# Latent cross-attention, causal rotary self-attention and gated experts, in four blocks

A Trainium2 kernel in raw Bass, and a series of changes to it. Each change is traced through the code, then its result is given.

The kernel runs four blocks in turn: weight and latent preparation, cross-attention over 16 batches, a causal rotary attention block over 8 row tiles, and a gated expert layer. Float32 operands are split into a high and a low float32r part, and `split_pair` sums three of the four products in PSUM. In `block_2` every compute engine walks the same `stages` list, in which each stage name has a lag, so one step holds stages of several row tiles. Most tile buffers there have two slots, chosen by `t % 2`. Order between engines there comes from explicit semaphore counts, and `Chain` orders dependent instructions on one engine.

## The inputs

The reference program's inputs, by name, type and shape:

~~~text
x: float32 [16, 64, 256]
ctx_1024: float32 [16, 1601, 256]
mask_BxS2_bk0: bool [16, 1601]
L0_xattn_g1: float32 [256]
L0_xattn_b1: float32 [256]
L0_xattn_g2: float32 [256]
L0_xattn_b2: float32 [256]
L0_xattn_Wq: float32 [256, 1024]
L0_xattn_Wkv: float32 [256, 2048]
L0_xattn_Wout: float32 [1024, 256]
L0_attn_W_q: float32 [256, 256]
L0_attn_b_q: float32 [256]
L0_attn_W_k: float32 [256, 256]
L0_attn_b_k: float32 [256]
L0_attn_W_v: float32 [256, 256]
L0_attn_b_v: float32 [256]
L0_attn_W_o: float32 [256, 256]
L0_attn_b_o: float32 [256]
L0_ffn_w1: float32 [4, 256, 1024]
L0_ffn_b1: float32 [4, 1024]
L0_ffn_w2: float32 [4, 1024, 256]
L0_ffn_b2: float32 [4, 256]
L0_ffn_wr: float32 [256, 4]
L0_ffn_br: float32 [4]
~~~

## The kernel

This version passes the check below. Parts that the changes do not touch are left out, as marked.

~~~python
from contextlib import ExitStack
import numpy as np
import concourse.bass as bass
from concourse import mybir
ALU = mybir.AluOpType
ACT = mybir.ActivationFunctionType
AX = mybir.AxisListType
F32 = mybir.dt.float32
F32R = mybir.dt.float32r
BF16 = mybir.dt.bfloat16
U8 = mybir.dt.uint8
P = 128
B, L, D = 16, 64, 256
N = 1601
KD = D // P
HX, DX = 16, 64
PAIRS = HX // 2
INNER = HX * DX
ROWS = B * L
RT = ROWS // P
CH = 13
KEYS = CH * P
LAST = N - 1
CPP = 12
TAIL = CPP * P
QTR = KEYS // 4
NEG = -3.0e38
EPS = 1e-5
GROUPS = [(0, 4), (4, 8), (8, 12), (12, 13)]
STAT = [*range(1, CH + 1), 0]
HL3 = ((0, 0), (0, 1), (1, 0))
X_UNITS = (0, 0, 0, 3, 3, 2, 2, 2, 2, 0, 0, 0, 0)
Y_UNITS = (2, 2, 2, 2, 2, 1, 1, 1, 0, 0, 0, 0, 0)
# ... lines 34 to 93 left out
def unit_events(i, j, first):
    ev = [("A", i, j)]
    if j == 0 and i < PAIRS - 1:
        ev += [("Q", i + 1)]
    if j == 1 and i > first:
        ev += [("P", i - 1)]
    if j == 3:
        ev += [("E", i)]
    return ev
def t_uses(ev):
    return [e for e in ev if e[0] in "YTQ"]
K_BANK = ((0, 1), (2, 3), (2, 3), (3, 3))
X_FIRST, X_MID, X_END = plan_x(True, False, True), plan_x(True, True, True), plan_x(False, True, False) + [("Y", 1)]
X_LAST = plan_x(True, True, False)
Y_FIRST, Y_MID, Y_LAST = plan_y(False, True), plan_y(True, True), plan_y(True, False)
USE0 = {e: n for n, e in enumerate(t_uses(X_FIRST + Y_FIRST))}
USE = {e: n for n, e in enumerate(t_uses(X_MID + Y_MID))}
NUSE0, NUSE = len(USE0), len(USE)
USE_END = {e: n for n, e in enumerate(t_uses(X_END))}
assert NUSE % 2 == 0
class Batch:
    def __init__(self, off, turn=None):
        self.off, self.turn = off, turn
    def lin(self, k, c):
        n = self.off * k + c
        return n if self.turn is None else self.turn * k + n
    def use(self, e):
        if self.turn is None and self.off == 0:
            return USE0[e]
        return self.lin(NUSE, NUSE0 - NUSE + (USE_END if self.off == B else USE)[e])
    def bank(self, e):
        if self.turn is None and self.off == 0:
            return USE0[e] % 2
        return (NUSE0 + (USE_END if self.off == B else USE)[e]) % 2
    def least(self, k, c):
        return self.off * k + c
def wait(eng, sem, batch, k, c):
    assert batch.turn is None or batch.least(k, c) > 0
    if batch.least(k, c) > 0:
        eng.wait_ge(sem, batch.lin(k, c))
def apart(ins, sem):
    return ins.wait_op(sem, 1, "sem-ge")
def periods(eng, step):
    step(Batch(0), X_FIRST, Y_FIRST)
    step(Batch(1), X_MID, Y_MID)
    with eng.Fori(0, B - 3) as turn:
        step(Batch(2, turn), X_MID, Y_MID)
    step(Batch(B - 1), X_LAST, Y_LAST)
    step(Batch(B), X_END, [])
def value_bank(h, c):
    slot = (c + h) % 3
    mine = 13 * h + c
    for m in range(mine - 1, mine - 14, -1):
        hh, cc = (m // 13) % 2, m % 13
        if (cc + hh) % 3 == slot:
            return slot, m + 1
def split_pair(pe, out, weights, moving, first, last):
    for n, (a, b) in enumerate(HL3):
        mm = pe.matmul(out, weights(a), moving(b), start=first and n == 0, stop=last and n == 2)
    return mm
class Context:
    NPOOL = 25
    def __init__(self, nc, ins, lat_scratch, q_scratch, W, ctx):
        def sb(name, shape, dt):
            return ctx.enter_context(nc.sbuf_tensor(name, shape, dt))
        def sem(name):
            return ctx.enter_context(nc.semaphore(name))
        self.W, self.rows, self.mask = W, ins["ctx"], ins["mask"]
        self.lat_scratch, self.q_scratch = lat_scratch, q_scratch
        self.raw = sb("raw", [P, CH + 1, D], F32)
        self.mask8 = sb("mask8", [P, N], U8)
        self.xn0 = sb("xn0", [P, D], F32)
        self.stats = sb("stats", [P, CH + 1, 6], F32)
        self.small = sb("small", [P, 7, CH + 1], F32)
        self.shift = sb("shift", [P, CH + 1], F32)
        self.rstd = sb("rstd", [P, CH + 1], F32)
        self.rows_in = [sem(f"rows_in{g}") for g in range(5)]
        self.q_in = sem("q_in")
        self.mask_in = sem("mask_in")
        self.stat_done = sem("stat_done")
        self.rstd_done = sem("rstd_done")
        self.norm_done = sem("norm_done")
        self.pool_step = sem("pool_step")
        self.keys_done = sem("keys_done")
        self.mask_done = sem("mask_done")
        self.qblk_high = sem("qblk_high")
        self.qblk_done = sem("qblk_done")
        self.t_full = sem("t_full")
        self.k_full = sem("k_full")
        self.score_out = sem("score_out")
        self.val_done = sem("val_done")
# ... lines 185 to 194 left out
    def load_centre(self, sp, n, index):
        wait(sp, self.keys_done, n, 4, 0)
        wait(sp, self.k_full, n, 8, 0)
        sp.dma_start(self.raw[:, 13, :], self.rows[index, LAST, :].partition_broadcast(P)).then_inc(self.rows_in[4], 16)
    def moments(self, dve, n, g):
        wait(dve, self.rows_in[g], n, 32 if g == 3 else 16, 32 if g == 3 else 16)
        for c in range(*GROUPS[g]) if g < 4 else [13]:
            dve.bn_stats(self.stats[:, STAT[c], :], self.raw[:, c, :]).then_inc(self.stat_done, 1)
    def q_block_low(self, dve, n, queries):
        W = self.W
        for h in range(2):
            s = slice(h * L, h * L + L)
            wait(dve, self.qblk_high, n, 2, h + 1)
            dve.tensor_tensor(W["qblk"][s, :, 1, s], queries[s, :, :], W["qblk"][s, :, 0, s].bitcast(F32), ALU.subtract
                              ).then_inc(self.qblk_done, 1)
    def normalise(self, act, n, *chunks):
        wait(act, self.rstd_done, n, 2, 1 if chunks[-1] < 8 else 2)
        for c in chunks:
            s = slice(L, P) if c == 12 else slice(0, P)
            m = STAT[c]
            act.activation(self.raw[s, c, :], self.raw[s, c, :], ACT.Identity, bias=self.shift[s, m:m + 1],
                           scale=self.rstd[s, m:m + 1]).then_inc(self.norm_done, 1)
    def q_block_high(self, act, n, queries):
        for h in range(2):
            s = slice(h * L, h * L + L)
            act.activation(self.W["qblk"][s, :, 0, s], queries[s, :, :], ACT.Copy).then_inc(self.qblk_high, 1)
    def mask_bias(self, pool, n):
        bias, mask8 = self.W["bias"], self.mask8
        wait(pool, self.mask_in, n, 16, 16)
        wait(pool, self.score_out, n, 32, 0)
        apart(pool.tensor_scalar(bias[:, 0:TAIL], mask8[:, 0:TAIL], -NEG, NEG, ALU.mult, ALU.add), self.mask_in
              ).then_inc(self.mask_done, 1)
        pool.tensor_scalar(bias[:, TAIL + L:KEYS + 1], mask8[:, TAIL:N], -NEG, NEG, ALU.mult, ALU.add
                           ).then_inc(self.mask_done, 1)
    def prepare(self, pool, n):
        W, raw, xn0 = self.W, self.raw, self.xn0
        k = [0]
        def link(ins):
            k[0] += 1
            ins.then_inc(self.pool_step, 1)
            pool.wait_ge(self.pool_step, n.lin(self.NPOOL, k[0]))
        def deviations(part, cols):
# ... lines 237 to 248 left out
            link(pool.tensor_tensor(self.rstd[:, cols], var, W["neghalf"][:, cols], ALU.pow))
            pool.tensor_tensor(self.shift[:, cols], self.rstd[:, cols], negmean, ALU.mult).then_inc(self.rstd_done, 1)
        def centre(g):
            wait(pool, self.norm_done, n, 14, 4 * g + 5)
            rows = raw[:, 4 * g:4 * g + 4, :]
            link(pool.tensor_tensor(rows, rows, raw[:, 13:14, :].to_broadcast([P, 4, D]), ALU.subtract))
            pool.tensor_tensor(rows, rows, W["g1"][:, :].unsqueeze(1).to_broadcast([P, 4, D]), ALU.mult
                               ).then_inc(self.keys_done, 1)
# ... lines 257 to 271 left out
        link(pool.tensor_tensor(raw[L:P, 12, :], raw[L:P, 12, :], W["g1"][L:P, :], ALU.mult))
        pool.tensor_tensor(raw[0:L, 12, :], raw[0:L, 12, :], xn0[0:L, :], ALU.subtract).then_inc(self.keys_done, 1)
        wait(pool, self.keys_done, n, 4, 4)
        assert k[0] == self.NPOOL
def block_0(nc, ins, F, W, ctx):
    def sb(name, shape, dt):
        return ctx.enter_context(nc.sbuf_tensor(name, shape, dt))
    def sem(name):
        return ctx.enter_context(nc.semaphore(name))
# ... lines 281 to 295 left out
    bank = [ctx.enter_context(nc.psum_tensor(f"bank0_{n}", [P, 512], F32)) for n in range(4)]
# ... lines 297 to 322 left out
    def _(sp):
        sp.dma_start(x[:, :, :], ins["x"].rearrange("(t p) d -> p t d", p=P)).then_inc(x_in, 16)
        sp.dma_start(g2[:, :], ins["g2"].partition_broadcast(P)).then_inc(g2_in, 16)
        sp.dma_start(b2[:, :], ins["b2x"].partition_broadcast(P)).then_inc(g2_in, 16)
        sp.dma_start(wraw[:, 0, :].rearrange("p (k n) -> p k n", k=KD), ins["wq"].rearrange("(k p) n -> p k n", p=P)
                     ).then_inc(w_in[0], 16)
# ... lines 329 to 331 left out
        sp.dma_start(W["g1"][:, :], ins["g1"].partition_broadcast(P)).then_inc(g1_in, 16)
        sp.dma_start(W["b1"][:, :], ins["b1x"].partition_broadcast(P)).then_inc(g1_in, 16)
        sp.dma_start(F.mask8[:, :], F.mask[0, :].partition_broadcast(P)).then_inc(F.mask_in, 16)
        sp.dma_start(wraw[:, 1, :].rearrange("p (k n) -> p k n", k=PAIRS), ins["wkT"].rearrange("(k p) n -> p k n", p=P)
# ... lines 336 to 348 left out
    def _(pool):
        chain = [0]
        def link(ins):
            chain[0] += 1
            ins.then_inc(pool0, 1)
            pool.wait_ge(pool0, chain[0])
# ... lines 355 to 365 left out
        link(pool.tensor_tensor(rstd2[:, :], var2[:, :], W["neghalf"][:, 0:RT], ALU.pow))
        pool.tensor_tensor(rboth[:, :], rstd1[:, :], rstd2[:, :], ALU.mult).then_inc(rboth_done, 1)
        pool.wait_ge(wh_done, 1)
        for k in range(KD):
# ... lines 370 to 376 left out
    def _(dve):
# ... lines 378 to 384 left out
        for t in range(RT):
            dve.wait_ge(mv_done, t + 1)
            dve.scalar_tensor_tensor(out=lat[:, t, :], in0=x[:, t, :], scalar=mv[:, t, 0:1], in1=g2[:, :],
                                     op0=ALU.subtract, op1=ALU.mult).then_inc(scaled, 1)
        dve.wait_ge(rboth_done, 1)
        for t in range(RT):
            dve.wait_ge(scaled, t + 1)
            dve.scalar_tensor_tensor(out=lat[:, t, :], in0=lat[:, t, :], scalar=rboth[:, t:t + 1], in1=b2[:, :],
                                     op0=ALU.mult, op1=ALU.add).then_inc(lat_done, 1)
        for n in range(4):
            dve.wait_ge(high_done, n + 1)
# ... lines 396 to 402 left out
        for n in (1, 2):
            src, to = splits[n]
            dve.wait_ge(wh_done, n + 1)
            dve.tensor_tensor(to[:, :, 1, :], src, to[:, :, 0, :].bitcast(F32), ALU.subtract).then_inc(wl_done, 1)
    @block.scalar
    def _(act):
# ... lines 409 to 455 left out
def block_1(nc, F, y_scratch, shared, ctx):
    W = shared
    def sb(name, shape, dt):
        return ctx.enter_context(nc.sbuf_tensor(name, shape, dt))
    def ps(name):
        return ctx.enter_context(nc.psum_tensor(name, [P, 512], F32))
    def sem(name):
        return ctx.enter_context(nc.semaphore(name))
# ... lines 464 to 500 left out
        def load_q_mask(n, index):
            wait(sp, mask_done, n, 2, 0)
            wait(sp, qblk_done, n, 2, 0)
            sp.dma_start(q32[:, :, :], F.q_scratch[index]).then_inc(q_in, 16)
            sp.dma_start(F.mask8[:, :], F.mask[index, :].partition_broadcast(P)).then_inc(mask_in, 16)
        def store_y(b, h, e, index):
            sp.wait_ge(t_done, b.use(e) + 1)
            sp.dma_start(y_scratch[index, :, 4 * h:4 * h + 4, :], ystage[:, h, :, :]).then_inc(y_out[h], 16)
# ... lines 509 to 527 left out
    def _(pool):
        def step(b, x, y):
            if ("Q", 0) in x and b.off > 0:
                F.mask_bias(pool, b)
            if ("B",) in y:
                F.prepare(pool, Batch(b.off + 1, b.turn))
        periods(pool, step)
    @block.scalar
    def _(act):
        def half(b, events):
            for e in events:
# ... lines 539 to 546 left out
                if kind == "T":
                    when, c = e[1:]
                    slot, need = value_bank(min(when, 1), c)
                    wait(act, pv_done, b, 26, need - (26 if when == 1 else 0))
                    act.activation(probT[:, slot, 0, :], bank[:, :], ACT.Copy).then_inc(t_high, 1)
                if kind == "Q":
# ... lines 553 to 555 left out
                if kind == "K":
                    k, g = e[1:]
                    a, z = GROUPS[g]
                    bank, at = s_bank[K_BANK[g][k]], 2 * P * k if g == 3 else 0
                    wait(act, k_full, b, 8, 8 if g == 3 else 2 * g + k + 1)
                    wait(act, score_out, b, 32, 0)
                    if g == 3:
# ... lines 563 to 590 left out
    def _(dve):
        def half(b, events):
            for e in events:
# ... lines 594 to 601 left out
                if kind == "T":
                    slot, _ = value_bank(min(e[1], 1), e[2])
                    dve.tensor_tensor(probT[:, slot, 1, :], bank[:, :], probT[:, slot, 0, :].bitcast(F32),
                                      ALU.subtract).then_inc(t_done, 1)
                if kind == "Q":
                    dve.tensor_tensor(qkT[:, e[1] % 2, :, 1, :], bank[:, 0:KD * P].rearrange("p (k x) -> p k x", k=KD),
                                      qkT[:, e[1] % 2, :, 0, :].bitcast(F32), ALU.subtract).then_inc(t_done, 1)
                if kind == "K":
                    k, g = e[1:]
                    a, z = GROUPS[g]
                    bank, at = s_bank[K_BANK[g][k]], 2 * P * k if g == 3 else 0
                    wait(dve, k_high, b, 8, 8 if g == 3 else 2 * g + k + 1)
                    dve.tensor_tensor(keyT[:, k, 1, a * P:z * P], bank[:, at:at + (z - a) * P],
                                      keyT[:, k, 0, a * P:z * P].bitcast(F32), ALU.subtract).then_inc(k_done, 1)
                if kind == "A":
                    i, j = e[1:]
# ... lines 618 to 631 left out
                if kind == "P":
# ... lines 633 to 635 left out
                    wait(dve, rsum_done, b, 8, i + 1)
                    dve.tensor_scalar(prob[:, i, :], prob[:, i, :], rsum[:, i:i + 1], None, ALU.mult).then_inc(prob_done, 1)
                if kind == "O":
                    h = e[1]
# ... lines 640 to 661 left out
    def _(pe):
        ident = W["ident"]
        def half(b, events):
            for e in events:
# ... lines 666 to 697 left out
                if kind == "K":
# ... lines 699 to 704 left out
                    if g >= 2:
                        wait(pe, k_done, b, 8, 3 + k if g == 2 else 6)
                    for c in range(a, z):
                        mm = pe.transpose(bank[:, at + (c - a) * P:at + (c - a + 1) * P], raw[:, c, k * P:(k + 1) * P],
# ... lines 709 to 715 left out
                if kind == "A":
# ... lines 717 to 719 left out
                    if i == 0:
                        wait(pe, k_done, b, 8, 2 * j + 2)
                    wait(pe, score_out, b, 32, 4 * i + j - 3)
                    for k in range(KD):
# ... lines 724 to 742 left out
def constants(nc, ctx):
    return {"ident": ctx.enter_context(nc.sbuf_tensor("ident", [P, P], F32)),
            "neghalf": ctx.enter_context(nc.sbuf_tensor("neghalf", [P, 16], F32))}
def shared(nc, ctx):
    def sb(name, shape, dt):
        return ctx.enter_context(nc.sbuf_tensor(name, shape, dt))
    return {
        "g1": sb("g1", [P, D], F32),
        "b1": sb("b1", [P, D], F32),
        "bias": sb("bias", [P, KEYS + 1], BF16),
        "qblk": sb("qblk", [P, PAIRS, 2, P], F32R),
        "wk": sb("wk", [P, PAIRS, 2, D], F32R),
        "wv": sb("wv", [P, KD, 2, INNER], F32R),
    }
def block_2(nc, ins, y_scratch, x2, xn2T, W, ctx):
    def sb(name, shape, dt):
        return ctx.enter_context(nc.sbuf_tensor(name, shape, dt))
    def sem(name):
        return ctx.enter_context(nc.semaphore(name))
    H, DH = 16, D // 16
# ... lines 763 to 785 left out
    qT = sb("qT", [P, 2, 4, P], F32)
    kblk = sb("kblk", [P, 2, 2, 2, 8, L], F32)
    sc = sb("sc", [P, 2, H, L], F32)
    mx = sb("mx", [P, 2, H], F32)
    sm = sb("sm", [P, 2, H], F32)
    rsm = sb("rsm", [P, 2, H], F32)
    pt = sb("pt", [P, 2, PAIRS, P], F32)
    att = sb("att", [P, 2, D], F32)
    attT = sb("attT", [P, 2, KD, 2, P], F32R)
    xn2 = sb("xn2", [P, 2, D], F32)
    st = sb("st2", [P, 2, 2, 6], F32)
    mv = sb("mv2", [P, 2, 2, 2], F32)
    ve = sb("ve2", [P, 2, 2], F32)
    rstd = sb("rstd2", [P, 2, 2], F32)
    bank = [ctx.enter_context(nc.psum_tensor(f"bank2_{n}", [P, 512], F32)) for n in range(8)]
    w_in = [sem(f"w2_in{n}") for n in range(4)]
    c_in = sem("c2_in")
    x_in = sem("x2_in")
    y_in = [sem(f"y2_in{n}") for n in range(2)]
    wh_done, wol_done, wl_done = sem("w2_high"), sem("wout_low"), sem("w2_low")
    y0_low = sem("y0_low")
    k_first = sem("k_first")
    pool_mask = sem("pool_mask")
    names = ("y_high y_low x1_full x1_done a_stat a_rstd xn_done xnT_full xnT_high xnT_low qk_full v_full qk_biased v_masked "
             "rot_cs rot_done v_done x1b_done r_full qT_done k_done s_full s_max s_exp sum_done p_full p_out pv_full att_done "
             "attT_full attT_high attT_low o_full x2_done d_stat d_rstd xn2_done xn2T_full xn2T_high xn2T_low").split()
    S = {n: sem(n) for n in names}
    own = {n: sem(f"own_{n}") for n in ("dve", "pool")}
    def stages(run):
        for s in range(-2, RT + 4):
            for name, lag in (("d3n", 4), ("a1", 0), ("d3", 4), ("a2n", 0), ("c1", 2), ("d1", 3), ("b1", 1), ("c1m", 2),
                              ("a2", 0), ("d2", 3), ("b1v", 1), ("c2", 2), ("b2", 1), ("c3", 2), ("a0", -2)):
                if 0 <= s - lag < RT:
                    run(name, s - lag)
    def twice(ap):
        return ap.rearrange("p (a l) -> p a l", l=L).unsqueeze(2).to_broadcast([P, 2 * KD, 2, L])
    def doubled(ap):
        return ap.rearrange("p k (b u l) -> p (k b) u l", b=2, u=2)
    def key_blocks(eng, z, t, j, done):
        eng.wait_ge(S["qT_done"], t + 1)
        if t >= 2:
            eng.wait_ge(S["s_full"], t - 1)
        for b in range(2):
            src = qT[:, z, 2 + j, b * L:b * L + L]
            eng.tensor_tensor(kblk[:, z, j, b, :, :], src.unsqueeze(1).to_broadcast([P, 8, L]),
                              headmask[:, :].unsqueeze(2).to_broadcast([P, 8, L]), ALU.mult).then_inc(done, 1)
    def y_low(eng, t):
        eng.wait_ge(S["y_high"], t + 1)
        eng.tensor_tensor(ysplit[:, t % 2, 1, :, :, :], yraw[:, t % 2, :, :, :].rearrange("p b a l -> p a b l"),
                          ysplit[:, t % 2, 0, :, :, :].bitcast(F32), ALU.subtract
                          ).then_inc(y0_low if t == 0 else S["y_low"], 1)
    def wait_y_low(eng, t):
        if t == 0:
            eng.wait_ge(y0_low, 1)
        else:
            eng.wait_ge(S["y_low"], t)
    class Chain:
        def __init__(self, eng, sem_):
            self.eng, self.sem, self.n = eng, sem_, 0
        def __call__(self, ins):
            self.n += 1
            ins.then_inc(self.sem, 1)
            self.eng.wait_ge(self.sem, self.n)
    weights = []
    at = 0
    for name, to, k in (("wout", wout, PAIRS), ("wqk", wqk, KD), ("wvs", wv, KD), ("wos", wo, KD)):
        n = to.shape[-1]
        weights.append((name, wtmp[:, at:at + k * n].rearrange("p (k n) -> p k n", k=k), to))
        at += k * n
    block = ctx.enter_context(nc.Block())
    @block.sync
    def _(sp):
        def load_weight(n):
            name, tmp, _ = weights[n]
            sp.dma_start(tmp, ins[name].rearrange("(k p) n -> p k n", p=P)).then_inc(w_in[n], 16)
        def load_y(rt):
            if rt >= 2:
                wait_y_low(sp, rt - 2)
            sp.dma_start(yraw[:, rt % 2, :, :, :].rearrange("p b a l -> p b (a l)"),
                         y_scratch[2 * rt:2 * rt + 2].rearrange("b p a l -> p b (a l)")).then_inc(y_in[rt % 2], 16)
        load_weight(0)
        load_y(0)
        load_weight(1)
        load_weight(2)
        load_y(1)
        sp.dma_start(xin[:, :, :], ins["x"].rearrange("(t p) d -> p t d", p=P)).then_inc(x_in, 16)
        for to, name in ((bqk, "bqk"), (bv, "bv"), (bo, "bo")):
            sp.dma_start(to[:, :], ins[name].partition_broadcast(P)).then_inc(c_in, 16)
        sp.dma_start(rot[:, :, :], ins["rot"]).then_inc(c_in, 16)
        for to, name in ((causal, "causal"), (headmask, "headmask"), (vmask, "vmask")):
            sp.dma_start(to[:, :], ins[name]).then_inc(c_in, 16)
        load_weight(3)
        for rt in range(2, RT):
            load_y(rt)
    @block.scalar
    def _(act):
        def high_weight(n):
            _, tmp, to = weights[n]
            act.wait_ge(w_in[n], 16)
            act.activation(to[:, :, 0, :], tmp, ACT.Copy).then_inc(wh_done, 1)
        high_weight(0)
        def run(name, t):
            z = t % 2
            if name == "a0":
                act.wait_ge(y_in[z], 16 * (t // 2 + 1))
                if t >= 2:
                    act.wait_ge(S["x1_full"], t - 1)
                act.activation(ysplit[:, z, 0, :, :, :], yraw[:, z, :, :, :].rearrange("p b a l -> p a b l"), ACT.Copy
                               ).then_inc(S["y_high"], 1)
                if t == 0:
                    for n in (1, 2, 3):
                        high_weight(n)
            if name == "a2":
                act.wait_ge(S["xnT_full"], t + 1)
                if t >= 2:
                    act.wait_ge(S["v_full"], t - 1)
                act.activation(doubled(xnT[:, z, 0, :, :]), twice(bank[1][:, 0:D]), ACT.Copy
                               ).then_inc(S["xnT_high"], 1)
            if name == "b2":
                act.wait_ge(S["r_full"], t + 1)
                if t >= 2:
                    act.wait_ge(S["s_full"], t - 1)
                    act.wait_ge(S["k_done"], 2 * t - 2)
                    act.wait_ge(k_first, 2 * t - 2)
                act.activation(qT[:, z, :, :], bank[2][:, :].rearrange("p (k x) -> p k x", k=4), ACT.Copy
                               ).then_inc(S["qT_done"], 1)
            if name == "c1m":
                act.wait_ge(S["s_max"], t + 1)
                act.activation(sc[:, z, :, :], sc[:, z, :, :], ACT.Exp, scale=DH ** -0.5).then_inc(S["s_exp"], 1)
            if name == "c2":
                for r in range(2):
                    act.wait_ge(S["p_full"], 2 * t + r + 1)
                    if t >= 2:
                        act.wait_ge(S["pv_full"], t - 1)
                    act.activation(pt[:, z, 4 * r:4 * r + 4, :], bank[(6, 4)[r]][:, :].rearrange("p (a x) -> p a x", a=4),
                                   ACT.Copy).then_inc(S["p_out"], 1)
            if name == "d1":
                act.wait_ge(S["attT_full"], t + 1)
                if t >= 2:
                    act.wait_ge(S["o_full"], t - 1)
                act.activation(attT[:, z, :, 0, :], bank[7][:, 0:D].rearrange("p (k x) -> p k x", k=KD), ACT.Copy
                               ).then_inc(S["attT_high"], 1)
            if name == "d3":
                act.wait_ge(S["xn2T_full"], t + 1)
                act.activation(xn2T[:, :, 0, t * P:(t + 1) * P], bank[7][:, 0:D].rearrange("p (k x) -> p k x", k=KD),
                               ACT.Copy).then_inc(S["xn2T_high"], 1)
        stages(run)
    @block.gpsimd
    def _(pool):
        link = Chain(pool, own["pool"])
        for n in (1, 2, 3):
            _, tmp, to = weights[n]
            pool.wait_ge(wh_done, n + 1)
            pool.tensor_tensor(to[:, :, 1, :], tmp, to[:, :, 0, :].bitcast(F32), ALU.subtract).then_inc(wl_done, 1)
        pool.wait_ge(c_in, 16 * 7)
        pool.tensor_tensor(bv[:, :], bv[:, :], vmask[:, :], ALU.mult).then_inc(pool_mask, 1)
        pool.wait_ge(pool_mask, 1)
        def moments(chain, z, t, stat, done):
            pool.wait_ge(S[stat], t + 1)
            link(pool.tensor_scalar(ve[:, chain, z:z + 1], mv[:, chain, z, 1:2], 1.0, EPS, ALU.mult, ALU.add))
            pool.tensor_tensor(rstd[:, chain, z:z + 1], ve[:, chain, z:z + 1], W["neghalf"][:, 0:1], ALU.pow
                               ).then_inc(S[done], 1)
        def run(name, t):
            z = t % 2
            if name == "a1":
                moments(0, z, t, "a_stat", "a_rstd")
            if name == "b1":
                pool.wait_ge(S["qk_biased"], t + 1)
                if t >= 2:
                    pool.wait_ge(S["r_full"], t - 1)
                cos, sin = (rot[:, n, :].unsqueeze(1).to_broadcast([P, 64, 8]) for n in range(2))
                src = qk[:, z, :].rearrange("p (a i) -> p a i", i=8)
                link(pool.tensor_tensor(rc[:, z, :].rearrange("p (a i) -> p a i", i=8), src, cos, ALU.mult))
                link(pool.tensor_tensor(rs[:, z, :].rearrange("p (a i) -> p a i", i=8), src, sin, ALU.mult))
                c, s, r = (m[:, z, :].rearrange("p (h two i) -> p h two i", two=2, i=8) for m in (rc, rs, rqk))
                pool.tensor_tensor(r[:, :, 0, :], c[:, :, 0, :], s[:, :, 1, :], ALU.subtract).then_inc(S["rot_done"], 1)
                pool.tensor_tensor(r[:, :, 1, :], s[:, :, 0, :], c[:, :, 1, :], ALU.add).then_inc(S["rot_done"], 1)
                pool.wait_ge(S["v_masked"], t + 1)
                pool.tensor_tensor(vblk[:, z, :, :], vblk[:, z, :, :], bv[:, :].unsqueeze(1).to_broadcast([P, 2, D]), ALU.add
                                   ).then_inc(S["v_done"], 1)
                pool.wait_ge(S["xn_done"], t + 1)
                pool.tensor_tensor(x1[:, t, :], x1[:, t, :], bo[:, :], ALU.add).then_inc(S["x1b_done"], 1)
            if name == "d2":
                moments(1, z, t, "d_stat", "d_rstd")
            if name == "b2":
                key_blocks(pool, z, t, 1, S["k_done"])
            if name == "a0" and t > 0:
                y_low(pool, t)
        stages(run)
    @block.vector
    def _(dve):
        link = Chain(dve, own["dve"])
        _, tmp, to = weights[0]
        dve.wait_ge(wh_done, 1)
        dve.tensor_tensor(to[:, :, 1, :], tmp, to[:, :, 0, :].bitcast(F32), ALU.subtract).then_inc(wol_done, 1)
        y_low(dve, 0)
        dve.wait_ge(c_in, 16 * 7)
        dve.wait_ge(x_in, 16)
        def low(to, src, high, done):
            dve.tensor_tensor(to, src, high.bitcast(F32), ALU.subtract).then_inc(S[done], 1)
        def run(name, t):
            z = t % 2
            if name == "a1":
                dve.wait_ge(S["x1_full"], t + 1)
                dve.tensor_tensor(x1[:, t, :], bank[0][:, 0:D], xin[:, t, :], ALU.add).then_inc(S["x1_done"], 1)
                dve.wait_ge(S["x1_done"], t + 1)
                link(dve.bn_stats(st[:, 0, z, :], x1[:, t, :]))
                dve.bn_aggr(mv[:, 0, z, :], st[:, 0, z, :]).then_inc(S["a_stat"], 1)
            if name == "a2n":
                dve.wait_ge(S["a_rstd"], t + 1)
                if t >= 2:
                    dve.wait_ge(S["xnT_full"], t - 1)
                dve.tensor_scalar(xn[:, z, :], x1[:, t, :], mv[:, 0, z, 0:1], rstd[:, 0, z:z + 1], ALU.subtract, ALU.mult
                                  ).then_inc(S["xn_done"], 1)
            if name == "a2":
                dve.wait_ge(S["xnT_high"], t + 1)
                low(doubled(xnT[:, z, 1, :, :]), twice(bank[1][:, 0:D]), doubled(xnT[:, z, 0, :, :]), "xnT_low")
            if name == "b1":
                dve.wait_ge(S["qk_full"], t + 1)
                if t >= 2:
                    dve.wait_ge(S["rot_done"], 2 * t - 2)
                dve.tensor_tensor(qk[:, z, :], bank[2][:, :], bqk[:, :], ALU.add).then_inc(S["qk_biased"], 1)
            if name == "b1v":
                dve.wait_ge(S["v_full"], t + 1)
                if t >= 2:
                    dve.wait_ge(S["pv_full"], t - 1)
                dve.tensor_tensor(vblk[:, z, :, :], bank[3][:, :].rearrange("p (b d) -> p b d", b=2),
                                  vmask[:, :].unsqueeze(1).to_broadcast([P, 2, D]), ALU.mult).then_inc(S["v_masked"], 1)
            if name == "b2":
                key_blocks(dve, z, t, 0, k_first)
            if name == "c1":
                dve.wait_ge(S["s_full"], t + 1)
                for j in range(2):
                    link(dve.tensor_tensor(sc[:, z, 8 * j:8 * j + 8, :], bank[4 + j][:, :].rearrange("p (h s) -> p h s", h=8),
                                           causal[:, :].unsqueeze(1).to_broadcast([P, 8, L]), ALU.add))
            if name == "c1m":
                link(dve.tensor_reduce(mx[:, z, :], sc[:, z, :, :], AX.X, ALU.max))
                dve.tensor_tensor(sc[:, z, :, :], sc[:, z, :, :], mx[:, z, :].unsqueeze(2).to_broadcast([P, H, L]),
                                  ALU.subtract).then_inc(S["s_max"], 1)
            if name == "c2":
                dve.wait_ge(S["s_exp"], t + 1)
                link(dve.tensor_reduce(sm[:, z, :], sc[:, z, :, :], AX.X, ALU.add))
                dve.reciprocal(rsm[:, z, :], sm[:, z, :]).then_inc(S["sum_done"], 1)
            if name == "c3":
                dve.wait_ge(S["sum_done"], t + 1)
                dve.wait_ge(S["pv_full"], t + 1)
                if t >= 2:
                    dve.wait_ge(S["attT_full"], t - 1)
                dve.tensor_tensor(att[:, z, :].rearrange("p (h i) -> p h i", h=H), bank[5][:, 0:D].rearrange("p (h i) -> p h i", h=H),
                                  rsm[:, z, :].unsqueeze(2).to_broadcast([P, H, DH]), ALU.mult).then_inc(S["att_done"], 1)
            if name == "d1":
                dve.wait_ge(S["attT_high"], t + 1)
                low(attT[:, z, :, 1, :], bank[7][:, 0:D].rearrange("p (k x) -> p k x", k=KD), attT[:, z, :, 0, :], "attT_low")
            if name == "d2":
                dve.wait_ge(S["o_full"], t + 1)
                dve.wait_ge(S["x1b_done"], t + 1)
# ... lines 1042 to 1044 left out
                dve.bn_aggr(mv[:, 1, z, :], st[:, 1, z, :]).then_inc(S["d_stat"], 1)
            if name == "d3n":
                dve.wait_ge(S["d_rstd"], t + 1)
                if t >= 2:
                    dve.wait_ge(S["xn2T_full"], t - 1)
                dve.tensor_scalar(xn2[:, z, :], x2[:, t, :], mv[:, 1, z, 0:1], rstd[:, 1, z:z + 1], ALU.subtract, ALU.mult
                                  ).then_inc(S["xn2_done"], 1)
            if name == "d3":
                dve.wait_ge(S["xn2T_high"], t + 1)
                low(xn2T[:, :, 1, t * P:(t + 1) * P], bank[7][:, 0:D].rearrange("p (k x) -> p k x", k=KD),
                    xn2T[:, :, 0, t * P:(t + 1) * P], "xn2T_low")
        stages(run)
    @block.tensor
    def _(pe):
        ident = W["ident"]
        def run(name, t):
            z = t % 2
            if name == "a1":
                pe.wait_ge(wol_done, 1)
                wait_y_low(pe, t)
                if t >= 1:
                    pe.wait_ge(S["x1_done"], t)
                for a in range(PAIRS):
                    mm = split_pair(pe, bank[0][:, 0:D], lambda q: ysplit[:, z, q, a, :, :].rearrange("p b l -> p (b l)"),
                                    lambda q: wout[:, a, q, :], a == 0, a == PAIRS - 1)
                mm.then_inc(S["x1_full"], 1)
            if name == "a2":
                pe.wait_ge(S["xn_done"], t + 1)
                if t >= 1:
                    pe.wait_ge(S["xnT_low"], t)
                for k in range(KD):
                    mm = pe.transpose(bank[1][:, k * P:(k + 1) * P], xn[:, z, k * P:(k + 1) * P], ident[:, :])
                mm.then_inc(S["xnT_full"], 1)
            if name == "b1":
                pe.wait_ge(S["xnT_low"], t + 1)
                pe.wait_ge(wl_done, 2)
                if t >= 1:
                    pe.wait_ge(S["qT_done"], t)
                for k in range(KD):
                    mm = split_pair(pe, bank[2][:, :], lambda q: xnT[:, z, q, k, L:L + P], lambda q: wqk[:, k, q, :],
# ... lines 1085 to 1100 left out
            if name == "c1":
                pe.wait_ge(k_first, 2 * t + 2)
                pe.wait_ge(S["k_done"], 2 * t + 2)
                if t >= 1:
                    pe.wait_ge(S["p_out"], 2 * t)
# ... lines 1106 to 1150 left out
HT = HID // P
def block_3(nc, ins, out, x2, xn2T, ctx):
    def sb(name, shape, dt):
        return ctx.enter_context(nc.sbuf_tensor(name, shape, dt))
    def sem(name):
        return ctx.enter_context(nc.semaphore(name))
# ... lines 1157 to 1179 left out
    hbank = [ctx.enter_context(nc.psum_tensor(f"hbank{n}", [P, 512], F32)) for n in range(3)]
    ybank = [ctx.enter_context(nc.psum_tensor(f"ybank{n}", [P, 512], F32)) for n in range(3)]
    rbank = ctx.enter_context(nc.psum_tensor("rbank", [P, 512], F32))
# ... lines 1183 to 1202 left out
    out_done3 = sem("out_done3")
    def experts(eng, body):
        body(Batch(0), True)
        with eng.Fori(0, E4 - 2) as turn:
            body(Batch(1, turn), True)
        body(Batch(E4 - 1), False)
    block = ctx.enter_context(nc.Block())
    @block.sync
    def _(sp):
        def load_w1(n):
            wait(sp, w1_done, n, 1, 0)
            sp.dma_start(w1raw[:, :, :], ins["w1"][n.lin(1, 0)].rearrange("(k p) n -> p k n", p=P)).then_inc(w1_in, 16)
        def load_w2(n):
            wait(sp, w2_done, n, 1, 0)
            sp.dma_start(w2raw[:, :, :], ins["w2"][n.lin(1, 0)].rearrange("(k p) n -> p k n", p=P)).then_inc(w2_in, 16)
            wait(sp, h_gelu, n, 16, 0)
            wait(sp, gb_done, n, 1, 0)
            sp.dma_start(b1[:, 0, :], ins["b1"][n.lin(1, 0)]).then_inc(b1_in, 16)
        sp.dma_start(wrraw[:, :, :], ins["wr"].rearrange("(k p) n -> p k n", p=P)).then_inc(r_in, 16)
        sp.dma_start(br[:, :], ins["br"].partition_broadcast(P)).then_inc(r_in, 16)
        load_w1(Batch(0))
        load_w2(Batch(0))
        sp.dma_start(b2[:, :, :].rearrange("p e d -> p (e d)"), ins["b2e"].partition_broadcast(P)).then_inc(b2_in, 16)
        def body(e, more):
            if more:
                n = Batch(e.off + 1, e.turn)
                load_w1(n)
                load_w2(n)
# ... lines 1231 to 1236 left out
    def _(act):
        def split_w1(e):
            wait(act, w1_in, e, 16, 16)
            wait(act, h_full, e, 16, 0)
            act.activation(w1[:, :, 0, :], w1raw[:, :, :], ACT.Copy).then_inc(w1_high, 1)
# ... lines 1242 to 1246 left out
        def body(e, more):
            wait(act, b1_in, e, 16, 16)
            act.activation(gb[:, :], b1[:, 0, :], ACT.Gelu).then_inc(gb_done, 1)
            wait(act, w2_in, e, 16, 16)
            wait(act, y_full, e, 9, 0)
            wait(act, gb_done, e, 1, 1)
            act.activation(gbs[:, 0, :, :], gb[:, :].unsqueeze(2).to_broadcast([P, HT, P]), ACT.Copy).then_inc(gb_high, 1)
            for m in range(2 * HT):
                half, t = divmod(m, HT)
# ... lines 1256 to 1258 left out
                wait(act, h_done, e, 16, m - 1)
                act.activation(hid[:, z, :], hbank[z][:, :], ACT.Gelu, bias=b1[:, 0, t:t + 1]).then_inc(h_gelu, 1)
                wait(act, h_gelu, e, 16, m + 1)
                act.activation(hT[:, t, 0, s], hid[:, z, :], ACT.Copy).then_inc(h_high, 1)
# ... lines 1263 to 1268 left out
    def _(dve):
        chain = [0]
        def link(ins):
            chain[0] += 1
            ins.then_inc(own, 1)
            dve.wait_ge(own, chain[0])
        def split_w1(e):
            wait(dve, w1_high, e, 1, 1)
            dve.tensor_tensor(w1[:, :, 1, :], w1raw[:, :, :], w1[:, :, 0, :].bitcast(F32), ALU.subtract).then_inc(w1_done, 1)
        dve.wait_ge(wr_high, 1)
        dve.tensor_tensor(wr[:, :, 1, :], wrraw[:, :, :], wr[:, :, 0, :].bitcast(F32), ALU.subtract).then_inc(wr_done, 1)
        dve.wait_ge(r_full, 1)
        dve.wait_ge(r_in, 32)
# ... lines 1282 to 1300 left out
        link(dve.tensor_tensor(b2[:, 2, :], b2[:, 2, :], b2[:, 3, :], ALU.add))
        dve.tensor_tensor(csum[:, :], b2[:, 0, :], b2[:, 2, :], ALU.add).then_inc(c_add, 1)
        split_w1(Batch(0))
        def body(e, more):
            wait(dve, gb_high, e, 1, 1)
            dve.tensor_tensor(gbs[:, 1, :, :], gb[:, :].unsqueeze(2).to_broadcast([P, HT, P]), gbs[:, 0, :, :].bitcast(F32),
                              ALU.subtract).then_inc(gb_low, 1)
            wait(dve, y_add, e, 8, 0)
            dve.tensor_copy(gcur[:, :], gate[:, :, e.lin(1, 0)]).then_inc(g_cur, 1)
            for m in range(2 * HT):
                half, t = divmod(m, HT)
                s = slice(half * 512, half * 512 + 512)
                wait(dve, h_high, e, 16, m + 1)
                dve.tensor_tensor(hT[:, t, 1, s], hid[:, m % 2, :], hT[:, t, 0, s].bitcast(F32), ALU.subtract).then_inc(h_done, 1)
                if m == 3:
                    wait(dve, w2_high, e, 1, 1)
# ... lines 1317 to 1326 left out
            for t in range(RT):
                wait(dve, y_full, e, 9, t + 2)
                wait(dve, y_add, e, 8, t - 1)
                dve.tensor_tensor(ydiff[:, t % 2, :], ybank[(t + 1) % 3][:, 0:D], cexp[:, :], ALU.subtract).then_inc(y_got, 1)
                wait(dve, y_got, e, 9, t + 2)
                dve.scalar_tensor_tensor(out=x2[:, t, :], in0=ydiff[:, t % 2, :], scalar=gcur[:, t:t + 1], in1=x2[:, t, :],
                                         op0=ALU.mult, op1=ALU.add).then_inc(y_add, 1)
        experts(dve, body)
        dve.wait_ge(c_add, E4 + 1)
# ... lines 1336 to 1370 left out
def build(nc, ins, out, lat_scratch, q_scratch, y_scratch):
    with ExitStack() as ctx:
        W = constants(nc, ctx)
        with ExitStack() as cross:
            X = W | shared(nc, cross)
            F = Context(nc, ins, lat_scratch, q_scratch, X, cross)
# ... lines 1377 to 1380 left out
        with ExitStack() as kept:
            x2 = kept.enter_context(nc.sbuf_tensor("x2", [P, RT, D], F32))
            xn2T = kept.enter_context(nc.sbuf_tensor("xn2T", [P, KD, 2, ROWS], F32R))
# ... lines 1384 to 1387 left out
def kernel(**inputs):
    import concourse.bacc as bacc
    from concourse.bass_utils import run_bass_kernel_spmd
    def flat(name):
        return np.ascontiguousarray(inputs[name])
    def lay(a):
        return np.ascontiguousarray(a)
# ... lines 1395 to 1419 left out
    for name, a in arrays.items():
        in_map[f"in_{name}"] = a
        ins[name] = nc.dram_tensor(f"in_{name}", a.shape, mybir.dt.from_np(a.dtype), kind="ExternalInput").ap()
    out = nc.dram_tensor("out", (ROWS, D), F32, kind="ExternalOutput").ap()
    lat_scratch = nc.dram_tensor("lat_scratch", (B, L, D), F32, kind="Internal").ap()
    q_scratch = nc.dram_tensor("q_scratch", (B, P, PAIRS, L), F32, kind="Internal").ap()
    y_scratch = nc.dram_tensor("y_scratch", (B, P, PAIRS, L), F32, kind="Internal").ap()
# ... lines 1427 to 1430 left out
~~~

## The check

Each version is built for the chip and then run in the instruction-level simulator with its race detector on. The run must end, and the outputs must be finite and agree with the reference within bounds. A version can fail by a data race (a PSUM bank conflict among them), a semaphore race, a deadlock, NaN or inf, wrong values, a read of memory that it has not written, or a refusal by the build. The simulator fills memory that was never written with NaN and refuses most reads of bytes that still belong to an earlier tile.

## Change 1, to the kernel above

~~~diff
--- before.py
+++ after.py
@@ -1005,20 +1005,23 @@
                 if t >= 2:
                     dve.wait_ge(S["rot_done"], 2 * t - 2)
                 dve.tensor_tensor(qk[:, z, :], bank[2][:, :], bqk[:, :], ALU.add).then_inc(S["qk_biased"], 1)
-            if name == "b1v":
                 dve.wait_ge(S["v_full"], t + 1)
                 if t >= 2:
                     dve.wait_ge(S["pv_full"], t - 1)
                 dve.tensor_tensor(vblk[:, z, :, :], bank[3][:, :].rearrange("p (b d) -> p b d", b=2),
                                   vmask[:, :].unsqueeze(1).to_broadcast([P, 2, D]), ALU.mult).then_inc(S["v_masked"], 1)
             if name == "b2":
-                key_blocks(dve, z, t, 0, k_first)
+                dve.wait_ge(S["qT_done"], t + 1)
+                for j in range(2):
+                    for b in range(2):
+                        src = bank[2][:, D + j * P + b * L:D + j * P + b * L + L]
+                        dve.tensor_tensor(kblk[:, z, j, b, :, :], src.unsqueeze(1).to_broadcast([P, 8, L]),
+                                          headmask[:, :].unsqueeze(2).to_broadcast([P, 8, L]), ALU.mult).then_inc(S["k_done"], 1)
             if name == "c1":
                 dve.wait_ge(S["s_full"], t + 1)
                 for j in range(2):
                     link(dve.tensor_tensor(sc[:, z, 8 * j:8 * j + 8, :], bank[4 + j][:, :].rearrange("p (h s) -> p h s", h=8),
                                            causal[:, :].unsqueeze(1).to_broadcast([P, 8, L]), ALU.add))
-            if name == "c1m":
                 link(dve.tensor_reduce(mx[:, z, :], sc[:, z, :, :], AX.X, ALU.max))
                 dve.tensor_tensor(sc[:, z, :, :], sc[:, z, :, :], mx[:, z, :].unsqueeze(2).to_broadcast([P, H, L]),
                                   ALU.subtract).then_inc(S["s_max"], 1)
~~~

On VectorE the change folds `b1v` into `b1` and `c1m` into `c1`, and builds both `kblk` halves straight from `bank[2]`, counting on `k_done` instead of calling `key_blocks` with `k_first`. Two things are to be checked: whether `k_first` still reaches every count that TensorE and ScalarE wait for, and whether each `kblk` half has one writer ordered against the readers and later writers of `kblk` and `bank[2]`.

The call `key_blocks(dve, z, t, 0, k_first)` raised `k_first` by two per tile, once for each `b`. The diff removes it, and the loop in its place raises `k_done`. TensorE's `pe.wait_ge(k_first, 2 * t + 2)` stays, so `c1` of tile 0 is left wanting 2. That is a fault, but `c1` of tile 0 belongs to step 2.

`b2` of tile 0 belongs to step 1. There VectorE's loop over `j` writes `kblk[:, 0, 0]` and also `kblk[:, 0, 1]`. GpSimd still runs `key_blocks(pool, z, t, 1, S["k_done"])`, which writes `kblk[:, 0, 1]` too. Both engines wait only for `qT_done` at 1, and the `s_full` guard in `key_blocks` starts at `t >= 2`. Neither engine waits for the other, so two unordered writes meet in `kblk[:, 0, 1, 0]`. This data race comes a step ahead of the starved wait.

`bank[2]` loses its guard as well: TensorE's next `b1` waits for `qT_done`, which ScalarE raises before VectorE's new reads. That write also belongs to step 2.

Verdict: it fails with a data race.

Result: the version failed with a data race.

~~~text
RaceCondition: Single-core race (core 0)
WRITE(kblk) without proper synchronization with prior op WRITE(kblk) which is DVE instruction #2711, but this WRITE is only synchronized with DVE instructions through #2707.
Prior Instruction I-6676 : DVE TensorTensor out=[dt.float32@kblk_set+1024:[[4096, 128], [1, 512]]] in=[dt.float32@bank2_2_set+384:[[512, 128], [0, 8], [1, 64]], dt.float32@headmask_set:[[8, 128], [1, 8], [0, 64]]] op=AluOpType.mult  update:S[k_done]++1
Current Instruction I-6463 :  PL TensorTensor wait:S[qT_done]>=1 out=[dt.float32@kblk_set+1024:[[4096, 128], [1, 512]]] in=[dt.float32@qT_set+384:[[1024, 128], [0, 8], [1, 64]], dt.float32@headmask_set:[[8, 128], [1, 8], [0, 64]]] op=AluOpType.mult  update:S[k_done]++1
~~~

## Change 2, to the kernel above

~~~diff
--- before.py
+++ after.py
@@ -1018,7 +1018,6 @@
                 for j in range(2):
                     link(dve.tensor_tensor(sc[:, z, 8 * j:8 * j + 8, :], bank[4 + j][:, :].rearrange("p (h s) -> p h s", h=8),
                                            causal[:, :].unsqueeze(1).to_broadcast([P, 8, L]), ALU.add))
-            if name == "c1m":
                 link(dve.tensor_reduce(mx[:, z, :], sc[:, z, :, :], AX.X, ALU.max))
                 dve.tensor_tensor(sc[:, z, :, :], sc[:, z, :, :], mx[:, z, :].unsqueeze(2).to_broadcast([P, H, L]),
                                   ALU.subtract).then_inc(S["s_max"], 1)
~~~

The change moves VectorE's max reduction and max subtraction on `sc` from stage `c1m` into `c1`, while ScalarE's Exp stays in `c1m`. Two things are to be checked: whether VectorE can reach `s_max` in `c1` without a wait that depends on its own later stages, and whether the `link` waits and `s_max` still order every write of `sc` and `mx` before its reader.

In step `s` VectorE's `c1` serves tile `t = s - 2` and opens with `dve.wait_ge(S["s_full"], t + 1)`. TensorE's `c1` waits for `k_first` and `k_done` at `2 * t + 2`, both raised in `b2` of step `s - 1`, and for `p_out` at `2 * t`, raised by ScalarE's `c2` of step `s - 1`. The moved lines add only `link` waits on VectorE's own counter. So `s_max` needs nothing from VectorE's `d1` or `b1`, and ScalarE's Exp in `c1m` asks for a count raised earlier in the list.

Each `link` raises the counter and waits for it before the next VectorE instruction. The two adds into `sc` therefore land before the reduction reads them, and `mx` lands before the subtraction. The subtraction raises `s_max`, Exp waits for `t + 1`, and `c2` waits for `s_exp`.

Tile `t + 2` reuses slot `z`. By then VectorE has passed the `s_exp` wait of tile `t`, which lies behind that tile's subtraction, so `mx[:, z]` is free. The first overwrite of `sc[:, z]` is still the add that heads `c1`.

Verdict: it passes the check.

Result: the version passed the check.

## Change 3, on top of change 2

~~~diff
--- before.py
+++ after.py
@@ -803,7 +803,6 @@
     x_in = sem("x2_in")
     y_in = [sem(f"y2_in{n}") for n in range(2)]
     wh_done, wol_done, wl_done = sem("w2_high"), sem("wout_low"), sem("w2_low")
-    y0_low = sem("y0_low")
     k_first = sem("k_first")
     pool_mask = sem("pool_mask")
     names = ("y_high y_low x1_full x1_done a_stat a_rstd xn_done xnT_full xnT_high xnT_low qk_full v_full qk_biased v_masked "
@@ -812,9 +811,9 @@
     S = {n: sem(n) for n in names}
     own = {n: sem(f"own_{n}") for n in ("dve", "pool")}
     def stages(run):
-        for s in range(-2, RT + 4):
-            for name, lag in (("d3n", 4), ("a1", 0), ("d3", 4), ("a2n", 0), ("c1", 2), ("d1", 3), ("b1", 1), ("c1m", 2),
-                              ("a2", 0), ("d2", 3), ("b1v", 1), ("c2", 2), ("b2", 1), ("c3", 2), ("a0", -2)):
+        for s in range(-1, RT + 4):
+            for name, lag in (("d3n", 4), ("a1", 0), ("d3", 4), ("a2n", 0), ("c1", 2), ("d1", 3), ("b1", 1), ("a2", 0),
+                              ("d2", 3), ("c2", 2), ("c3", 2), ("b2", 1), ("a0", -1)):
                 if 0 <= s - lag < RT:
                     run(name, s - lag)
     def twice(ap):
@@ -832,13 +831,7 @@
     def y_low(eng, t):
         eng.wait_ge(S["y_high"], t + 1)
         eng.tensor_tensor(ysplit[:, t % 2, 1, :, :, :], yraw[:, t % 2, :, :, :].rearrange("p b a l -> p a b l"),
-                          ysplit[:, t % 2, 0, :, :, :].bitcast(F32), ALU.subtract
-                          ).then_inc(y0_low if t == 0 else S["y_low"], 1)
-    def wait_y_low(eng, t):
-        if t == 0:
-            eng.wait_ge(y0_low, 1)
-        else:
-            eng.wait_ge(S["y_low"], t)
+                          ysplit[:, t % 2, 0, :, :, :].bitcast(F32), ALU.subtract).then_inc(S["y_low"], 1)
     class Chain:
         def __init__(self, eng, sem_):
             self.eng, self.sem, self.n = eng, sem_, 0
@@ -860,7 +853,7 @@
             sp.dma_start(tmp, ins[name].rearrange("(k p) n -> p k n", p=P)).then_inc(w_in[n], 16)
         def load_y(rt):
             if rt >= 2:
-                wait_y_low(sp, rt - 2)
+                sp.wait_ge(S["y_low"], rt - 1)
             sp.dma_start(yraw[:, rt % 2, :, :, :].rearrange("p b a l -> p b (a l)"),
                          y_scratch[2 * rt:2 * rt + 2].rearrange("b p a l -> p b (a l)")).then_inc(y_in[rt % 2], 16)
         load_weight(0)
@@ -909,7 +902,7 @@
                     act.wait_ge(k_first, 2 * t - 2)
                 act.activation(qT[:, z, :, :], bank[2][:, :].rearrange("p (k x) -> p k x", k=4), ACT.Copy
                                ).then_inc(S["qT_done"], 1)
-            if name == "c1m":
+            if name == "c1":
                 act.wait_ge(S["s_max"], t + 1)
                 act.activation(sc[:, z, :, :], sc[:, z, :, :], ACT.Exp, scale=DH ** -0.5).then_inc(S["s_exp"], 1)
             if name == "c2":
@@ -1005,7 +998,6 @@
                 if t >= 2:
                     dve.wait_ge(S["rot_done"], 2 * t - 2)
                 dve.tensor_tensor(qk[:, z, :], bank[2][:, :], bqk[:, :], ALU.add).then_inc(S["qk_biased"], 1)
-            if name == "b1v":
                 dve.wait_ge(S["v_full"], t + 1)
                 if t >= 2:
                     dve.wait_ge(S["pv_full"], t - 1)
@@ -1060,7 +1052,7 @@
             z = t % 2
             if name == "a1":
                 pe.wait_ge(wol_done, 1)
-                wait_y_low(pe, t)
+                pe.wait_ge(S["y_low"], t + 1)
                 if t >= 1:
                     pe.wait_ge(S["x1_done"], t)
                 for a in range(PAIRS):
~~~

The change replaces `y0_low` with `y_low` for tile 0, issues `a0` one step ahead instead of two, drops stages `c1m` and `b1v`, and puts `c3` before `b2`. Two things are to be checked: whether VectorE's tile-0 increment of `y_low` always precedes GpSimd's tile-1 increment, and whether the new stage order leaves no engine waiting on work queued behind its own wait.

VectorE issues `y_low(dve, 0)` ahead of its loop, taking `y_low` from 0 to 1. With lag -1, GpSimd's first increment is tile 1, in `a0` of step 0. Earlier in that step GpSimd's `a1` waits for `a_stat` at 1. VectorE raises `a_stat` after `x1_full` at 1, and TensorE's matmuls for that stand behind `pe.wait_ge(S["y_low"], t + 1)`. GpSimd's increment thus follows VectorE's, and the 1 that `load_y(2)` awaits always means tile 0. The 1 + 7 increments reach the 8 that tile 7 needs.

In step `s` ScalarE's Exp in `c1` waits for VectorE's `c1`. Before it VectorE needs `xn2T_high` from ScalarE's `d3`, ahead of `c1`; `a_rstd` from GpSimd's `a1`; and `s_full`, whose `k_first`, `k_done` and `p_out` counts come from step `s - 1`. The `vblk` copy in `b1` wants a `pv_full` count for which `c3` of step `s - 1` already waited. `c3` serves tile `s - 2` and `b2` builds `kblk` for tile `s - 1`, so swapping them reverses no dependence.

Verdict: it passes the check.

Result: the version passed the check.

## Change 4, on top of change 3

~~~diff
--- before.py
+++ after.py
@@ -811,9 +811,9 @@
     S = {n: sem(n) for n in names}
     own = {n: sem(f"own_{n}") for n in ("dve", "pool")}
     def stages(run):
-        for s in range(-1, RT + 4):
-            for name, lag in (("d3n", 4), ("a1", 0), ("d3", 4), ("a2n", 0), ("c1", 2), ("d1", 3), ("b1", 1), ("a2", 0),
-                              ("d2", 3), ("c2", 2), ("c3", 2), ("b2", 1), ("a0", -1)):
+        for s in range(-2, RT + 4):
+            for name, lag in (("d3n", 4), ("a1", 0), ("d3", 4), ("a2n", 0), ("c1", 2), ("d1", 3), ("b1", 1), ("c1m", 2),
+                              ("a2", 0), ("d2", 3), ("b1v", 1), ("c2", 2), ("b2", 1), ("c3", 2), ("a0", -2)):
                 if 0 <= s - lag < RT:
                     run(name, s - lag)
     def twice(ap):
@@ -902,7 +902,7 @@
                     act.wait_ge(k_first, 2 * t - 2)
                 act.activation(qT[:, z, :, :], bank[2][:, :].rearrange("p (k x) -> p k x", k=4), ACT.Copy
                                ).then_inc(S["qT_done"], 1)
-            if name == "c1":
+            if name == "c1m":
                 act.wait_ge(S["s_max"], t + 1)
                 act.activation(sc[:, z, :, :], sc[:, z, :, :], ACT.Exp, scale=DH ** -0.5).then_inc(S["s_exp"], 1)
             if name == "c2":
@@ -998,6 +998,7 @@
                 if t >= 2:
                     dve.wait_ge(S["rot_done"], 2 * t - 2)
                 dve.tensor_tensor(qk[:, z, :], bank[2][:, :], bqk[:, :], ALU.add).then_inc(S["qk_biased"], 1)
+            if name == "b1v":
                 dve.wait_ge(S["v_full"], t + 1)
                 if t >= 2:
                     dve.wait_ge(S["pv_full"], t - 1)
@@ -1010,6 +1011,7 @@
                 for j in range(2):
                     link(dve.tensor_tensor(sc[:, z, 8 * j:8 * j + 8, :], bank[4 + j][:, :].rearrange("p (h s) -> p h s", h=8),
                                            causal[:, :].unsqueeze(1).to_broadcast([P, 8, L]), ALU.add))
+            if name == "c1m":
                 link(dve.tensor_reduce(mx[:, z, :], sc[:, z, :, :], AX.X, ALU.max))
                 dve.tensor_tensor(sc[:, z, :, :], sc[:, z, :, :], mx[:, z, :].unsqueeze(2).to_broadcast([P, H, L]),
                                   ALU.subtract).then_inc(S["s_max"], 1)
~~~

The change restores the longer `stages` list with `c1m`, `b1v` and `a0` two steps ahead, and keeps `y_low` as the one semaphore for all tiles. Two things are to be checked: whether VectorE's tile-0 increment of `y_low` is ordered before GpSimd's tile-1 increment, and whether the split `c1m` and `b1v` branches run in an order that satisfies every `s_max` and `v_masked` wait.

With `a0` at lag -2, GpSimd's tile 1 runs in step -1, before any `a1`. `y_low(pool, t)` waits there for `y_high` at 2, and GpSimd's earlier waits are on `wh_done`, `c_in` and its own `pool_mask`. ScalarE and DMAs raise the first two, and ScalarE raises `y_high`. VectorE's `y_low(dve, 0)` waits for `y_high` at 1 on its own queue. No wait puts GpSimd's increment behind VectorE's, yet both go to `y_low`.

`load_y(2)` waits for `rt - 1`, which is 1, so it passes after whichever lands first. If GpSimd's lands first, the DMA overwrites `yraw[:, 0]` while VectorE may still be reading it. TensorE's `a1` of tile 0 also wants 1 and could then read `ysplit[:, 0, 1]` unwritten. This is a semaphore race on `y_low`.

The split branches hold. VectorE's `d1`, ahead of `c1m`, needs `attT_high` from ScalarE's `d1`, which also precedes ScalarE's `c1m`. Up to `b1v` VectorE asks GpSimd only for `a_rstd` of the same step's `a1` and for counts of earlier steps.

Verdict: it fails with a semaphore race.

Result: the version failed with a semaphore race.

~~~text
SemaphoreRace: Pool (I-6440) increments semaphore 173:y_low from 1 to 2 and is not ordered after SP (I-6231)'s wait for it >= 1, which can be met by DVE (I-6646) (incremented it to 1) and also by this update: on hardware the wait may pass after either.
~~~

## Change 5, to the kernel above

~~~diff
--- before.py
+++ after.py
@@ -1005,7 +1005,6 @@
                 if t >= 2:
                     dve.wait_ge(S["rot_done"], 2 * t - 2)
                 dve.tensor_tensor(qk[:, z, :], bank[2][:, :], bqk[:, :], ALU.add).then_inc(S["qk_biased"], 1)
-            if name == "b1v":
                 dve.wait_ge(S["v_full"], t + 1)
                 if t >= 2:
                     dve.wait_ge(S["pv_full"], t - 1)
~~~

The change moves VectorE's masked copy of `bank[3]` into `vblk` from stage `b1v` to the end of `b1`. Two things are to be checked: whether `v_full` and `pv_full` reach the awaited counts without work that VectorE issues after `b1`, and whether `vblk[:, z]` is free of its earlier readers and writers when the earlier write starts.

The waits for `v_full` at `t + 1` and, from tile 2, `pv_full` at `t - 1` now stand at the end of `b1`, in step `t + 1`. In step `t` VectorE's `c3` served tile `t - 2` and waited for `pv_full` at `t - 1`, so that count is already met. The product in `bank[3]` reads `xnT`, which ScalarE's `a2` guards with `v_full`, and VectorE wrote its low half in `a2` of step `t`. The list holds `c1m`, `a2` and `d2` between `b1` and `b1v`; TensorE's `a2` asks for `xn_done` from `a2n`, which VectorE issues ahead of `b1`.

Slot `z` of `vblk` was last used by tile `t - 2`. TensorE's reads are covered by `pv_full`. GpSimd's in-place add ran in its `b1` of step `t - 1`. VectorE's `a2n` in step `t` waited for `a_rstd` at `t + 1`, from an instruction behind that add, and the Trainium skill's "TensorE: Matmul & The Clock Gate" gives each GpSimd core a strict FIFO. The slot is free, and GpSimd's next add still waits for `v_masked`.

Verdict: it passes the check.

Result: the version passed the check.

## Change 6, on top of change 2

~~~diff
--- before.py
+++ after.py
@@ -860,7 +860,7 @@
             sp.dma_start(tmp, ins[name].rearrange("(k p) n -> p k n", p=P)).then_inc(w_in[n], 16)
         def load_y(rt):
             if rt >= 2:
-                wait_y_low(sp, rt - 2)
+                sp.wait_ge(S["y_low"], rt - 1)
             sp.dma_start(yraw[:, rt % 2, :, :, :].rearrange("p b a l -> p b (a l)"),
                          y_scratch[2 * rt:2 * rt + 2].rearrange("b p a l -> p b (a l)")).then_inc(y_in[rt % 2], 16)
         load_weight(0)
@@ -909,7 +909,7 @@
                     act.wait_ge(k_first, 2 * t - 2)
                 act.activation(qT[:, z, :, :], bank[2][:, :].rearrange("p (k x) -> p k x", k=4), ACT.Copy
                                ).then_inc(S["qT_done"], 1)
-            if name == "c1m":
+            if name == "c1":
                 act.wait_ge(S["s_max"], t + 1)
                 act.activation(sc[:, z, :, :], sc[:, z, :, :], ACT.Exp, scale=DH ** -0.5).then_inc(S["s_exp"], 1)
             if name == "c2":
@@ -1018,6 +1018,7 @@
                 for j in range(2):
                     link(dve.tensor_tensor(sc[:, z, 8 * j:8 * j + 8, :], bank[4 + j][:, :].rearrange("p (h s) -> p h s", h=8),
                                            causal[:, :].unsqueeze(1).to_broadcast([P, 8, L]), ALU.add))
+            if name == "c1m":
                 link(dve.tensor_reduce(mx[:, z, :], sc[:, z, :, :], AX.X, ALU.max))
                 dve.tensor_tensor(sc[:, z, :, :], sc[:, z, :, :], mx[:, z, :].unsqueeze(2).to_broadcast([P, H, L]),
                                   ALU.subtract).then_inc(S["s_max"], 1)
~~~

The change makes `load_y` wait on `y_low` at `rt - 1`, moves ScalarE's Exp to `c1`, and returns VectorE's max work to `c1m`, keeping `y0_low`. Two things are to be checked: whether VectorE can reach `s_max` in `c1m` without needing ScalarE work queued behind the Exp, and whether the wait in `load_y(2)` covers VectorE's `y0_low` read of `yraw`.

ScalarE's Exp now waits for `s_max` in `c1`, ahead of ScalarE's `d1`. VectorE raises `s_max` in `c1m`, which its list puts after its own `d1`, and that `d1` waits for `attT_high` from ScalarE's `d1`. In step 3 ScalarE wants `s_max` at 2 before `d1` of tile 0, while VectorE wants `attT_high` at 1 before the subtraction that would give 2. This closes a circle, but not before step 3.

`y_low(eng, t)` sends tile 0's increment to `y0_low`, so `y_low` counts tiles 1 to 7. `load_y(2)` overwrites `yraw[:, 0]` and now waits for `y_low` at `rt - 1`, which is 1. GpSimd gives that count after tile 1, having read `yraw[:, 1]`. The last reader of tile 0 in `yraw[:, 0]` is VectorE's `y_low(dve, 0)`, whose only signal is `y0_low`.

GpSimd's tile 1 runs in `a0` of step -1 behind `y_high` at 2, and waits for nothing from VectorE. The DMA may therefore write slot 0 during VectorE's subtraction. This data race on `yraw` is met long before step 3.

Verdict: it fails with a data race.

Result: the version failed with a data race.

~~~text
RaceCondition: Single-core race (core 0)
WRITE(yraw) without proper synchronization with prior op READ(yraw) which is DVE instruction #2696, but this WRITE is only synchronized with DVE instructions through #2694. The current op is SDMA packets on HWDGE queue of SP (qSPDynamicHW) engines 0,1,2,3,4,5,6,7,8,9,10,11,12,13,14,15 (#186 on engine 0).
Prior Instruction I-6646 : DVE TensorTensor wait:S[y_high]>=1 out=[dt.float32r@ysplit_set+1024:[[4096, 128], [1, 1024]]] in=[dt.float32@yraw_set:[[2048, 128], [64, 8], [512, 2], [1, 64]], dt.float32@ysplit_set:[[4096, 128], [1, 1024]]] op=AluOpType.subtract  update:S[y0_low]++1
[cut]
~~~
